# A change to a kernel

A Trainium2 kernel in raw Bass. Each change is traced through the code before it is run; then its result is given, and at the end why.

## The inputs

From the reference program:

~~~python
kernel_name = 'mk_conv_preact_d1_conv_nhwc768_9e1717'
_drawn_inputs = setup_inputs
def setup_inputs(seed: int = 0):
    np.random.seed(seed)
    _w = jnp.asarray
    def _rec_inputs():
        import jax
        import jax.numpy as jnp
        _gk = jax.random.key(seed)
        x = -0.0001538 + 1 * jax.random.normal(jax.random.fold_in(_gk, 1), (8, 32, 32, 768), jnp.float32)
        return x
    x = _rec_inputs()
    def _L0_conv_setup():
        import jax, jax.numpy as jnp
        import numpy as np
        B, Hs, Ws, DIM = (8, 32, 32, 768)
        NH, HD = (12, 64)
        def get_rel_pos(size, rel_pos):
            coords = jnp.arange(size)[:, None] - jnp.arange(size)[None, :] + (size - 1)
            return rel_pos[coords]
        key = jax.random.key(seed)
        ks = jax.random.split(key, 7)
        inv = 1.0 / np.sqrt(DIM)
        return {'x': jax.random.normal(ks[0], (B, Hs, Ws, DIM), jnp.float32), 'qkv_w': jax.random.normal(ks[1], (3 * DIM, DIM), jnp.float32) * inv, 'qkv_b': jax.random.normal(ks[2], (3 * DIM,), jnp.float32) * 0.02, 'proj_w': jax.random.normal(ks[3], (DIM, DIM), jnp.float32) * inv, 'proj_b': jax.random.normal(ks[4], (DIM,), jnp.float32) * 0.02, 'rel_pos_h': jax.random.normal(ks[5], (2 * Hs - 1, HD), jnp.float32) * 0.02, 'rel_pos_w': jax.random.normal(ks[6], (2 * Ws - 1, HD), jnp.float32) * 0.02}
    _L0_conv_all = _L0_conv_setup()
    _L0_conv_in = {k: v for k, v in _L0_conv_all.items() if k in ('qkv_w', 'qkv_b', 'proj_w', 'proj_b', 'rel_pos_h', 'rel_pos_w', )}
    del _L0_conv_all
    return {
        "x": x,
        "L0_conv_qkv_w": _L0_conv_in["qkv_w"],
        "L0_conv_qkv_b": _L0_conv_in["qkv_b"],
        "L0_conv_proj_w": _L0_conv_in["proj_w"],
        "L0_conv_proj_b": _L0_conv_in["proj_b"],
        "L0_conv_rel_pos_h": _L0_conv_in["rel_pos_h"],
        "L0_conv_rel_pos_w": _L0_conv_in["rel_pos_w"],
    }
def setup_inputs(seed=0):
    import zlib
    import numpy as np
    out = dict(_drawn_inputs(seed))
    spreads = {}
    factors = {'L0_conv_qkv_b': 2.739,
     'L0_conv_proj_b': 2.841,
     'L0_conv_rel_pos_h': 3.294,
     'L0_conv_rel_pos_w': 2.838}
    for name, (base, spread) in spreads.items():
        noise = np.random.default_rng([zlib.crc32(name.encode()), seed]).standard_normal(out[name].shape)
        drawn = base * np.exp(spread * noise) if base else spread * noise
        out[name] = jnp.asarray(drawn.astype(out[name].dtype))
    for name, factor in factors.items():
        out[name] = (out[name] * factor).astype(out[name].dtype)
    return out
~~~

## The kernel

This version passes the check below. Parts that the changes do not touch are left out, as marked.

~~~python
from contextlib import ExitStack
import numpy as np
import concourse.bass as bass
from concourse import mybir
F32 = mybir.dt.float32
F32R = mybir.dt.float32r
ACT = mybir.ActivationFunctionType
ALU = mybir.AluOpType
AX_X = mybir.AxisListType.X
P = 128
B, HS, WS, C = 8, 32, 32, 768
T = HS * WS
HALF = T // 2
QUAD = P // 4
NH, D = 12, 64
NPAIR = NH // 2
NIT = B * NPAIR
CB = C // P
KB = T // P
# ... lines 20 to 24 left out
def positive(value):
    return not isinstance(value, int) or value > 0
def words(ap):
    return ap.bitcast(F32)
def project_qkv(nc, x_t, w_t, bias_cols, group_mean, qk_hi, qk_lo, v_rows):
    QK = 2 * CB
    VN = C // 2
    VG = 2 * (HALF // P)
    NG = QK + VG
    BANKS, SLOTS = 5, 4
    with ExitStack() as ctx:
        sb = lambda name, shape, dt: ctx.enter_context(nc.sbuf_tensor(name, shape, dt))
        sem = lambda name: ctx.enter_context(nc.semaphore(name))
# ... lines 38 to 58 left out
        ps = ctx.enter_context(nc.psum_tensor("ps_qkv", [P, BANKS, HALF], F32))
# ... lines 60 to 63 left out
        w_hi_done = sem("w_hi_done")
# ... lines 65 to 84 left out
        def _(sp):
# ... lines 86 to 101 left out
            def image(i, last):
                for h in range(2):
# ... lines 104 to 117 left out
                    for g in range(VG):
                        sp.wait_ge(v_out, VG + n * VG + g + 1)
                        kb, c = h * (HALF // P) + g // 2, g % 2
                        dst = v_rows[i, c * (NPAIR // 2):(c + 1) * (NPAIR // 2), :, kb, :].rearrange("j p d -> p j d")
# ... lines 122 to 130 left out
        def _(act):
# ... lines 132 to 175 left out
        def _(pool):
# ... lines 177 to 180 left out
        def _(dve):
# ... lines 182 to 188 left out
            def statistics(i):
                base = 1 + i * STEPS
                first = isinstance(i, int) and i == 0
# ... lines 192 to 224 left out
            def image(i, last):
                normalise(2 * i + 1, 1, i)
                for h in range(2):
# ... lines 228 to 230 left out
                    for g in range(QK):
                        s = g % SLOTS
                        first = isinstance(n, int) and n == 0
# ... lines 234 to 256 left out
        def _(pe):
# ... lines 258 to 260 left out
            def image(i, last):
                for h in range(2):
                    n = 2 * i + h
                    pe.wait_ge(x_lo_done, n + 1)
                    for g in range(NG):
# ... lines 266 to 269 left out
                        else:
                            before = g - BANKS - QK if g >= BANKS else g - BANKS
                            pe.wait_ge(v_out, VG + n * VG + before + 1)
                        if g < QK:
                            out = ps[:, g % BANKS, :]
                            cols = slice(g * P, (g + 1) * P)
# ... lines 276 to 280 left out
                        else:
# ... lines 282 to 284 left out
                            cols = slice(2 * C + c * VN, 2 * C + (c + 1) * VN)
                            for k in range(CB):
                                a = [(x_hi, w_hi), (x_hi, w_lo), (x_lo, w_hi)]
                                for j, (x, w) in enumerate(a):
                                    last_mm = nc.tensor.matmul(out, x[:, h, k, toks], w[:, k, cols],
                                                               start=(k == 0 and j == 0), stop=(k == CB - 1 and j == 2))
                        last_mm.then_inc(group_done, 1)
                        first = isinstance(n, int) and n == 0
                        if h == 0 and not last and g == (QK + 5 if first else QK - 2):
                            group_average(gmean_ps, part_mean, moments[:, :], i + 1)
                        if h == 0 and not last and g == (QK + 7 if first else QK + 2):
# ... lines 296 to 298 left out
            group_average(gvar_ps, part_var, spread[:, 0:2], 0)
            pe.wait_ge(q_lo_done, 3)
            image(0, False)
# ... lines 302 to 315 stand in the diff
        sem = lambda name: ctx.enter_context(nc.semaphore(name))
        two = lambda name, shape, dt: [sb(f"{name}{i}", shape, dt) for i in range(2)]
        q_pair = [sb(f"q_pair{i}", [P, 2, T], F32R) for i in range(3)]
        k_crossed = two("k_crossed", [P, 2, T], F32R)
        q_biased = two("q_biased", [P, 2, T], F32R)
        k_biased = two("k_biased", [P, 2, T], F32R)
        q_max, k_max = ([shared[:, (2 * a + s) * 2 * T:(2 * a + s + 1) * 2 * T].rearrange("p (e t) -> p e t", e=2)
                         for s in range(2)] for a in range(2))
        q_local = two("q_local", [P, NVAR, HALF], F32R)
        k_local = sb("k_local", [P, 2 * P], F32R)
        v = two("v", [P, KB, P], F32)
        table_hi = sb("table_hi", [P, P], F32R)
# ... lines 328 to 333 stand in the diff
        den = sb("den", [P, HALF], F32)
        den_cols = sb("den_cols", [P, 2 * T // P], F32)
        rec_cols = sb("rec_cols", [P, 2 * T // P], F32)
        rec = sb("rec", [P, T], F32)
        o = sb("o", [P, T], F32)
        ones = sb("ones", [P, D], F32)
# ... lines 340 to 342 left out
        mx_t = sb("mx_t", [2 * KB, P], F32R)
        ps_s = pb("ps_s", [P, 2, T])
        ps_o = pb("ps_o", [P, T])
# ... lines 346 to 357 stand in the diff
        w_hi_done, w_lo_done = sem("w_hi_done2"), sem("w_lo_done")
        k_copied, q_copied = sem("k_copied"), sem("q_copied")
        tile_done, max_done, max_ready, max_t_ps, max_t_done = (
            sem(n) for n in ("tile_done", "max_done", "max_ready", "max_t_ps", "max_t_done"))
        wp_in = [sem(f"wp_in{i}") for i in range(4)]
        wp_hi_done, wp_lo_done = sem("wp_hi_done"), sem("wp_lo_done")
        s_done, exp_done, pv_done = sem("s_done"), sem("exp_done"), sem("pv_done")
        sums = [sem("sum0"), sem("sum1")]
        den_done, den_out, rec_small, raw_out, o_done = (
            sem(n) for n in ("den_done", "den_out", "rec_small", "raw_out", "o_done"))
        block = ctx.enter_context(nc.Block())
        SCORES = 2 * KB
# ... lines 370 to 390 stand in the diff
            for n in range(3):
                pair(n, n)
            with engine.Fori(0, NIT // 6 - 1) as j:
                for i in range(6):
                    pair(6 * j + 3 + i, (3 + i) % 6)
            for n in range(NIT - 3, NIT):
                pair(n, n % 6)
        def last_in_bank(bank, t):
            return max((i for i in range(t) if BANK[i] == bank), default=None)
        def offs_bank(n, c):
# ... lines 401 to 408 stand in the diff
        def _(sp):
            both = lambda src, n: src[n].rearrange("(e p) t -> p e t", e=2)
            def load_pair(n, u):
                sp.dma_start(words(q_pair[u][own[0], :, :]), both(q_hi_d, n)).then_inc(pair_in, 16)
                sp.dma_start(words(q_pair[u][own[1], :, :]), both(q_lo_d, n)).then_inc(pair_in, 16)
            def load_crossed(n, s):
                sp.dma_start(words(k_crossed[s][own[0], :, :]), both(k_lo_d, n)).then_inc(crossed_in, 16)
                sp.dma_start(words(k_crossed[s][own[1], :, :]), both(k_hi_d, n)).then_inc(crossed_in, 16)
            def load_w_high(n, s):
                sp.wait_ge(w_hi_done, 2 * (n + 1))
# ... lines 419 to 469 stand in the diff
            def load_wp(k):
                sp.dma_start(wp_slots[k % 4], proj_w_t[k * P:(k + 1) * P, :]).then_inc(wp_in[k % 4], 16)
            sp.wait_ge(memsets, 1)
            for a, table in enumerate(rel_tables):
                for e in range(2):
                    sp.dma_start(offs[own[e], 0, a * D:a * D + NREL], table).then_inc(tables_in, 16)
            load_pair(0, 0)
            load_max_operands(0, 0)
            sp.dma_start(raw[w_rows, :], one_hots[HS:]).then_inc(consts_in, 16)
            sp.dma_start(raw[top_rows, :], one_hots[0:HS]).then_inc(consts_in, 16)
            sp.dma_start(rec[w_rows, :], one_hots[HS:]).then_inc(consts_in, 16)
            sp.dma_start(rec[top_rows, :], one_hots[HS:]).then_inc(consts_in, 16)
            sp.dma_start(o[:, 0:2 * P], local_hots).then_inc(consts_in, 16)
            sp.dma_start(ident[:, :], identity).then_inc(consts_in, 16)
# ... lines 484 to 499 stand in the diff
            load_max_rows(0, 0)
            def pair(n, i):
                s = i % 2
                more = before(n, NIT - 2)
                if positive(SCORES * n):
                    sp.wait_ge(s_done, SCORES * n)
                if more:
                    load_pair(n + 2, (i + 2) % 3)
                if before(n, NIT - 1):
                    load_crossed(n + 1, 1 - s)
                    load_local(n + 1, 1 - s)
                    load_w_high(n + 1, 1 - s)
                    if positive(KB * n):
                        sp.wait_ge(pv_done, KB * n)
                    load_v(n + 1, 1 - s)
                if more:
                    sp.wait_ge(tile_done, TILES * (n + 1))
                    sp.wait_ge(k_copied, n + 1)
# ... lines 518 to 534 stand in the diff
                    for k in range(4, CB):
                        sp.wait_ge(wp_lo_done, k - 3)
                        load_wp(k)
                if before(n, NIT - 1):
                    load_max_rows(n + 1, 1 - s)
            pairs(sp, pair)
            store_o(NIT - 2)
            store_o(NIT - 1)
            sp.wait_ge(o_stored, 16 * NIT)
        @block.gpsimd
        def _(pool):
            nc.gpsimd.memset(offs[:, 0, 0:P], 0.0).then_inc(memsets, 1)
            nc.gpsimd.memset(ones[:, :], 1.0).then_inc(memsets, 1)
            nc.gpsimd.memset(mx[:, :], 0.0).then_inc(memsets, 1)
            def w_low(n, s, e):
# ... lines 550 to 556 stand in the diff
                w_low(0, 0, e)
                pool.wait_ge(w_lo_done, e + 1)
            def pair(n, i):
                if before(n, NIT - 1):
                    if positive(n):
                        for e in range(2):
                            pool.wait_ge(sums[e], (KB - 1) * n)
                    for e in range(2):
                        w_low(n + 1, 1 - i % 2, e)
                        pool.wait_ge(w_lo_done, 2 * (n + 1) + e + 1)
                for kb in range(1, KB):
                    for e in range(2):
                        pool.wait_ge(exp_done, SCORES * n + 2 * kb + e + 1)
                        if kb == 1:
                            if positive(n):
                                pool.wait_ge(den_done, n)
                            nc.gpsimd.tensor_tensor(prob_sum[:, e, :], prob[:, e, 0, :], prob[:, e, 1, :], ALU.add).then_inc(sums[e], 1)
                        else:
                            pool.wait_ge(sums[e], (KB - 1) * n + kb - 1)
                            nc.gpsimd.tensor_tensor(prob_sum[:, e, :], prob_sum[:, e, :], prob[:, e, kb % SLOTS, :],
# ... lines 577 to 579 left out
        def _(act):
            act.wait_ge(tables_in, 16 * 4)
            nc.scalar.activation(table_hi[:, :], offs[:, 0, 0:P], ACT.Identity).then_inc(table_hi_done, 1)
            act.wait_ge(tables_done, 1)
            def copy_offs(n, c):
# ... lines 585 to 594 stand in the diff
                if positive(n):
                    act.wait_ge(o_done, n)
                nc.scalar.activation(raw[:, :], ps_o[:, :], ACT.Identity).then_inc(raw_out, 1)
            def copy_k(n, s):
                act.wait_ge(max_in, MAX_IN * (n + 1))
                if positive(SCORES * (n - 1)):
                    act.wait_ge(s_done, SCORES * (n - 1))
                nc.scalar.activation(k_biased[s][own[0], :, :], words(k_max[s][own[0], :, :]), ACT.Identity).then_inc(k_copied, 1)
            def copy_q(n, s, u):
                act.wait_ge(pair_in, 32 * (n + 1))
                if positive(SCORES * (n - 1)):
# ... lines 606 to 621 stand in the diff
            for s in range(2):
                for e in range(2):
                    nc.scalar.activation(k_max[s][own[1], e, :], raw[own[1], :], ACT.Identity).then_inc(max_hots, 1)
# ... lines 625 to 627 left out
            for c in range(4):
                copy_offs(1, c)
            w_high(1, 1)
            def exp(n, kb, e):
                act.wait_ge(s_done, SCORES * n + 2 * kb + e + 1)
                if positive(KB * n + kb - SLOTS + 1):
# ... lines 634 to 636 left out
                nc.scalar.activation(prob[:, e, kb % SLOTS, :], ps_s[:, e, :], ACT.Exp).then_inc(exp_done, 1)
            def pair(n, i):
# ... lines 639 to 647 stand in the diff
                    if kb == 0 and positive(n):
# ... lines 649 to 656 stand in the diff
                        w_high(n + 2, s)
            pairs(act, pair)
            copy_output(NIT - 1)
        @block.vector
        def _(dve):
            dve.wait_ge(table_hi_done, 1)
            nc.vector.tensor_tensor(table_lo[:, :], offs[:, 0, 0:P], words(table_hi[:, :]), ALU.subtract).then_inc(tables_done, 1)
            def h_low(n, c):
                e, half, bank = c // 2, c % 2, offs_bank(n, c)
# ... lines 666 to 672 stand in the diff
                dve.wait_ge(tile_done, TILES * n + t + 1)
                if t == 0 and positive(n):
                    dve.wait_ge(max_ready, n)
                nc.vector.reduce_max(half_max[:, t:t + 1], aux[:, BANK[t] * HALF:(BANK[t] + 1) * HALF], AX_X).then_inc(max_done, 1)
            def negate_max(n):
                dve.wait_ge(max_done, TILES * (n + 1))
                if positive(n):
# ... lines 680 to 682 left out
                if positive(n):
                    dve.wait_ge(max_first_in, 16 * n)
                    dve.wait_ge(max_rest_in, 16 * (NVAR - 1) * n)
# ... lines 686 to 704 left out
            for c in range(4):
                h_low(1, c)
            for u in range(2 * KB):
                dve.wait_ge(tile_done, 2 * (u + 1))
                nc.vector.reduce_max(half_max[:, 2 * u:2 * u + 2], ps_s[:, u % 2, :].rearrange("p (h t) -> p h t", h=2),
                                     AX_X).then_inc(max_done, 2)
            dve.wait_ge(memsets, MEMSETS)
            negate_max(0)
            def pair(n, i):
                more = before(n, NIT - 2)
                last = isinstance(n, int) and n == NIT - 1
                def tiles(first, end):
                    if before(n, NIT - 1):
                        for t in range(first, end):
# ... lines 719 to 733 stand in the diff
                    negate_max(n + 1)
                if positive(n):
# ... lines 736 to 742 stand in the diff
                        dve.wait_ge(wp_hi_done, k + 1)
                        nc.vector.tensor_tensor(wp_lo[:, k, :], wp_slots[k % 4], words(wp_hi[:, k, :]),
                                                ALU.subtract).then_inc(wp_lo_done, 1)
            pairs(dve, pair)
            dve.wait_ge(den_done, NIT)
            nc.vector.reciprocal(rec[:, :], aux[:, :]).then_inc(last_rec, 1)
            dve.wait_ge(last_rec, 1)
            dve.wait_ge(raw_out, NIT)
            dve.wait_ge(o_stored, 16 * (NIT - 1))
            nc.vector.tensor_tensor(o[:, :], raw[:, :], rec[:, :], ALU.mult).then_inc(o_done, 1)
        @block.tensor
        def _(pe):
            def offsets(n, c, u):
                pe.wait_ge(pair_in, 32 * (n + 1))
                e, half, bank = c // 2, c % 2, offs_bank(n, c)
                cols, at = slice(half * HALF, (half + 1) * HALF), slice(bank * HALF, (bank + 1) * HALF)
                if isinstance(n, int) and n < 2:
                    if 4 * n + c >= 2:
# ... lines 761 to 768 stand in the diff
                e, qb, half = t // (2 * KB), t // 2 % KB, t % 2
                if t == 0:
                    pe.wait_ge(max_in, MAX_IN * (n + 1))
                    pe.wait_ge(w_hi_done, 2 * (n + 1))
                    pe.wait_ge(max_t_done, n)
# ... lines 774 to 785 stand in the diff
                mm.then_inc(tile_done, 1)
            def transpose_max(n):
                pe.wait_ge(max_ready, n + 1)
                nc.tensor.transpose(aux[:, 0:P], mx[:, :], ident[:, :]).then_inc(max_t_ps, 1)
            def local_scores(n, s, kb):
                if kb == 0:
                    pe.wait_ge(local_in, LOCAL_IN * (n + 1))
                    pe.wait_ge(max_first_in, 16 * (n + 1))
                if kb == 2:
                    pe.wait_ge(max_rest_in, 16 * (NVAR - 1) * (n + 1))
                if positive(SCORES * n + 2 * kb):
                    pe.wait_ge(exp_done, SCORES * n + 2 * kb)
                keys = slice(kb % 2 * P, (kb % 2 + 1) * P)
# ... lines 799 to 805 stand in the diff
                if kb == 0 and e == 0:
                    if j == 0:
                        pe.wait_ge(crossed_in, 32 * (n + 1))
# ... lines 809 to 815 stand in the diff
                    cols = slice(half * HALF, (half + 1) * HALF)
                    mm = nc.tensor.matmul(ps_s[:, e, cols], k[:, e, keys], q[:, e, cols], start=False, stop=(j == 1))
                if j == 1:
                    mm.then_inc(s_done, 1)
            def values(n, s, kb):
                pe.wait_ge(exp_done, SCORES * n + 2 * kb + 2)
                if kb == 0:
                    pe.wait_ge(v_in, 16 * (n + 1))
                    if positive(n):
                        pe.wait_ge(raw_out, n)
                for half in range(2):
                    for e in range(2):
                        cols = slice(half * HALF, (half + 1) * HALF)
                        mm = nc.tensor.matmul(ps_o[own[e], cols], v[s][:, kb, own[e]], prob[:, e, kb % SLOTS, cols],
# ... lines 830 to 840 stand in the diff
                    for half in range(2):
                        for e in range(2):
                            cols = slice(half * HALF, (half + 1) * HALF)
                            mm = nc.tensor.matmul(aux[own[e], cols], ones[:, :], prob_sum[:, e, cols], start=True, stop=True)
# ... lines 845 to 851 stand in the diff
            for n in range(2):
                for c in range(4):
                    offsets(n, c, n)
# ... lines 855 to 857 left out
            pe.wait_ge(max_in, MAX_IN)
            pe.wait_ge(w_hi_done, 2)
            for u in range(2 * KB):
                e, qb = u // KB, u % KB
                if u >= 2:
                    pe.wait_ge(max_done, 2 * (u - 1))
                for half in range(2):
                    cols = slice(half * HALF, (half + 1) * HALF)
                    mm = nc.tensor.matmul(ps_s[:, u % 2, cols], q_max[0][:, e, qb * P:(qb + 1) * P], k_max[0][:, e, cols],
                                          start=True, stop=True)
                mm.then_inc(tile_done, 2)
            pe.wait_ge(offs_out, 16)
            pe.wait_ge(h_lo_out, 8)
            transpose_max(0)
            pe.wait_ge(max_done, TILES)
            local_scores(0, 0, 0)
            def step(n, i, kb):
                s = i % 2
                t = FIRST_TILE[kb]
                more = before(n, NIT - 2)
                def fill(place):
                    nonlocal t
                    if before(n, NIT - 1):
                        for at, _ in TILE_AT[kb]:
# ... lines 882 to 889 stand in the diff
                scores(n, i, 0, kb, 0)
                fill(1)
# ... lines 892 to 899 left out
                elif positive(n):
                    values(n - 1, 1 - s, KB - 1)
                if kb == 1 and positive(n):
# ... lines 903 to 913 left out
def project_out(nc, x_t, o_pairs, w_hi, w_lo, v_bias_cols, bias_cols, out_t):
    with ExitStack() as ctx:
        sb = lambda name, shape, dt: ctx.enter_context(nc.sbuf_tensor(name, shape, dt))
        sem = lambda name: ctx.enter_context(nc.semaphore(name))
# ... lines 918 to 924 left out
        ps = ctx.enter_context(nc.psum_tensor("ps_y", [P, CB, HALF], F32))
# ... lines 926 to 933 left out
        def _(sp):
            def load_o(i, h):
                cols = slice(h * HALF, (h + 1) * HALF)
                sp.dma_start(o_raw[:, h], o_pairs[i].rearrange("j p t -> p j t")[:, :, cols]).then_inc(o_in[h], 16)
            def load_x(i, h):
                cols = slice(h * HALF, (h + 1) * HALF)
# ... lines 940 to 963 left out
        def _(act):
# ... lines 965 to 978 left out
        def _(dve):
# ... lines 980 to 1007 left out
        def _(pe):
            def image(i, first):
                for h in range(2):
                    n = 2 * i + h
                    pe.wait_ge(o_lo_done, n + 1)
                    for g in range(CB):
                        if not (first and h == 0):
                            pe.wait_ge(y_done, (n - 1) * CB + g + 1)
                        cols = slice(g * P, (g + 1) * P)
                        for k in range(CB):
                            for j, (w, o) in enumerate(((w_hi, o_hi), (w_hi, o_lo), (w_lo, o_hi))):
                                mm = nc.tensor.matmul(ps[:, g, :], w[:, k, cols], o[:, h, k, :],
                                                      start=(k == 0 and j == 0), stop=(k == CB - 1 and j == 2))
                        mm.then_inc(block_done, 1)
            image(0, True)
            with pe.Fori(1, B) as i:
                image(i, False)
def build(nc, io):
    scratch = lambda name, shape: nc.dram_tensor(name, shape, F32, kind="Internal").ap()
# ... lines 1027 to 1033 stand in the diff
    project_qkv(nc, io["x_t"], io["qkv_w_t"], io["qk_bias"], io["group_mean"],
                [by_image(a) for a in qk_hi], [by_image(a) for a in qk_lo],
                v_d.rearrange("(i j) p k d -> i j p k d", j=NPAIR))
    with ExitStack() as ctx:
# ... lines 1038 to 1044 stand in the diff
    q = np.arange(P) // PER_GROUP
# ... lines 1046 to 1055 stand in the diff
def kernel(x, L0_conv_qkv_w, L0_conv_qkv_b, L0_conv_proj_w, L0_conv_proj_b, L0_conv_rel_pos_h, L0_conv_rel_pos_w):
    import concourse.bacc as bacc
    from concourse.bass_utils import run_bass_kernel_spmd
    cols = lambda v: np.ascontiguousarray(np.asarray(v).reshape(-1, P).T)
    qkv_b = np.asarray(L0_conv_qkv_b)
    arrays = {
        "x_t": np.ascontiguousarray(np.asarray(x).reshape(B, T, C).transpose(0, 2, 1)),
        "qkv_w_t": np.ascontiguousarray(np.asarray(L0_conv_qkv_w).T),
        "proj_w_t": np.ascontiguousarray(np.asarray(L0_conv_proj_w).T),
# ... lines 1065 to 1071 stand in the diff
    nc = bacc.Bacc("TRN2", target_bir_lowering=False, num_devices=1)
    io = {n: nc.dram_tensor(n, a.shape, F32, kind="ExternalInput").ap() for n, a in arrays.items()}
    io["out_t"] = nc.dram_tensor("out_t", (B, C, T), F32, kind="ExternalOutput").ap()
    build(nc, io)
    result = run_bass_kernel_spmd(nc, [arrays], core_ids=[0])
    out = result.results[0]["out_t"]
    return np.ascontiguousarray(out.transpose(0, 2, 1)).reshape(B, HS, WS, C)
~~~

## The check

Each version is built for the chip and then run in the instruction-level simulator with its race detector on. The run must end, and the outputs must be finite and agree with the reference within bounds. A version can fail by a data race, a semaphore race, a deadlock, NaN or inf, wrong values, a read of memory that it has not written, or a refusal by the build. The simulator fills memory that was never written with NaN and refuses most reads of bytes that still belong to an earlier tile.

## Change 1, to the kernel above

~~~diff
--- before.py
+++ after.py
@@ -302,14 +302,13 @@
             with pe.Fori(1, B - 1) as i:
                 image(i, False)
             image(B - 1, True)
-def attend(nc, qk_hi, qk_lo, v_pairs, rel_tables, one_hots, local_hots, identity, h_scratch, w_scratch, den_scratch,
+def attend(nc, qk_hi, qk_lo, v_pairs, rel_tables, one_hots, local_hots, identity, h_scratch, h_shifted, w_scratch, den_scratch,
            rec_scratch, o_pairs, proj_w_t, shared):
     q_hi_d, k_hi_d = qk_hi
     q_lo_d, k_lo_d = qk_lo
     SLOTS = 4
     NVAR = HS // 8
     LOCAL = 17
-    HROWS = 2 * (D + HS - 1)
     with ExitStack() as ctx:
         sb = lambda name, shape, dt: ctx.enter_context(nc.sbuf_tensor(name, shape, dt))
         pb = lambda name, shape: ctx.enter_context(nc.psum_tensor(name, shape, F32))
@@ -328,6 +327,7 @@
         table_lo = sb("table_lo", [P, P], F32R)
         offs = sb("offs", [P, 2, T], F32)
         offs_low = sb("offs_low", [P, 2, T], F32)
+        by_column = lambda rows: rows.rearrange("p e t -> p (e t)").rearrange("p (w e h) -> p e h w", w=WS, e=2)
         prob = sb("prob", [P, 2, SLOTS, T], F32)
         prob_sum = sb("prob_sum", [P, 2, T], F32)
         raw = sb("raw", [P, T], F32)
@@ -346,12 +346,13 @@
         aux = pb("aux", [P, T])
         own = [slice(0, D), slice(D, P)]
         w_rows, top_rows = slice(D, D + WS), slice(D + WS, P)
-        w_raw = offs_low[w_rows, :, :]
+        offs_w, w_raw = by_column(offs[own[1], :, :]), by_column(offs_low[w_rows, :, :])
+        h_stored = [sem("h_stored0"), sem("h_stored1")]
         last_rec = sem("last_rec")
         tables_in, table_hi_done, tables_done = sem("tables_in"), sem("table_hi_done"), sem("tables_done")
         consts_in, max_hots, w_hots, memsets = sem("consts_in"), sem("max_hots"), sem("w_hots"), sem("memsets")
-        pair_in, crossed_in, local_in, max_in, w_in, offs_stored, max_first_in, max_rest_in, v_in, o_stored = (
-            sem(n) for n in ("pair_in", "crossed_in", "local_in", "max_in", "w_in", "offs_stored", "max_first_in",
+        pair_in, crossed_in, local_in, max_in, w_in, w_stored, h_shifted_done, max_first_in, max_rest_in, v_in, o_stored = (
+            sem(n) for n in ("pair_in", "crossed_in", "local_in", "max_in", "w_in", "w_stored", "h_shifted", "max_first_in",
                              "max_rest_in", "v_in", "o_stored"))
         den_stored, den_in, rec_stored, rec_in = (sem(n) for n in ("den_stored", "den_in", "rec_stored", "rec_in"))
         offs_done, offs_out, h_lo_out = sem("offs_done"), sem("offs_out"), sem("h_lo_out")
@@ -370,21 +371,20 @@
         TILES = 2 * 2 * KB
         TILE_AT = (((0, 0), (1, 1), (2, 0), (3, 1), (4, 0)),
                    ((0, 0), (1, 1), (3, 1)),
-                   ((0, 1), (1, 0), (2, 1), (4, 1)),
-                   ((0, 1), (1, 0), (2, 1), (4, 1)),
-                   ((0, 1), (1, 0), (2, 1), (4, 1)),
+                   ((1, 1), (3, 1)),
+                   ((0, 1), (2, 1), (4, 1)),
                    ((0, 1), (1, 0), (2, 1), (3, 0), (4, 1), (4, 0)),
-                   ((0, 0), (0, 1), (1, 0), (2, 1), (3, 0), (4, 1)),
+                   ((0, 1), (0, 0), (1, 1), (2, 0), (3, 1), (4, 0)),
+                   ((0, 1), (0, 0), (1, 1), (2, 0), (3, 1), (4, 0), (4, 1)),
                    ())
-        OFFS_STEP = (1, 2, 3, 4)
-        OFFS_PLACE = (2, 4, 4, 4)
+        OFFS_AT = ((1, 2), (2, 0), (2, 4), (3, 3))
         PER_STEP = [len(at) for at in TILE_AT]
         FIRST_TILE = [sum(PER_STEP[:kb]) for kb in range(KB + 1)]
         BANK = [bank for at in TILE_AT for _, bank in at]
         MEMSETS = 3
         LOCAL_IN = 16 * 4
         MAX_IN = 16 * 3
-        OFFS_STORED = 16 * 6
+        H_SHIFTED = 16 * 4
         wp_slots = [offs[:, 0, 0:C], offs[:, 1, 0:C], offs_low[:, 0, 0:C], offs_low[:, 1, 0:C]]
         wp_hi, wp_lo = (shared[:, i * CB * C:(i + 1) * CB * C].rearrange("p (k n) -> p k n", k=CB) for i in range(2))
         def pairs(engine, pair):
@@ -401,8 +401,6 @@
             return c % 2 if isinstance(n, int) and n < 2 else 0
         def before(n, end):
             return not isinstance(n, int) or n < end
-        def by_column(ap):
-            return ap.rearrange("p (w h) -> p h w", h=HS)
         def by_row(ap):
             return ap.rearrange("p (h w) -> p h w", w=WS)
         @block.sync
@@ -419,51 +417,43 @@
                 sp.dma_start(words(q_biased[s][top_rows, :, :]), words(q_max[s][w_rows, :, :])).then_inc(w_in, 16)
             def load_v(n, s):
                 sp.dma_start(v[s][:, :, :], v_pairs[n]).then_inc(v_in, 16)
-            def store_offs(n, s, e):
+            def store_h(n, s, e):
                 sp.wait_ge(offs_out, 8 * n + 4 * (e + 1))
-                sp.dma_start(w_scratch[s, e], offs[own[1], e, :]).then_inc(offs_stored, 16)
+                sp.dma_start(h_scratch[s, e, 0], offs[own[0], e, :]).then_inc(h_stored[e], 16)
                 sp.wait_ge(h_lo_out, 4 * n + 2 * (e + 1))
-                for low, src in enumerate((offs, offs_low)):
-                    dst = bass.AP(h_scratch.tensor, ((2 * s + e) * HROWS + low) * T, [[2 * T, D], [2 * T + WS, HS], [1, WS]])
-                    sp.dma_start(dst, by_row(src[own[0], e, :])).then_inc(offs_stored, 16)
+                sp.dma_start(h_scratch[s, e, 1], offs_low[own[0], e, :]).then_inc(h_stored[e], 16)
+            def store_w(n, s):
+                sp.dma_start(w_scratch[s], offs[own[1], :, :].rearrange("p e t -> p (e t)")).then_inc(w_stored, 16)
+            def shift_h(n, s, e):
+                sp.wait_ge(h_stored[e], 32 * (n + 1))
+                for low in range(2):
+                    src = bass.AP(h_scratch.tensor, ((2 * s + e) * 2 + low) * D * T, [[T, HS], [T + WS, HS], [1, WS]])
+                    dst = h_shifted[s, e].rearrange("(j low) t -> low j t", low=2)[low]
+                    sp.dma_start(dst.rearrange("j (a b) -> j a b", b=WS), src).then_inc(h_shifted_done, 16)
             def load_max_operands(n, s):
                 sp.dma_start(words(q_max[s][own[0], :, :]), both(q_hi_d, n)).then_inc(max_in, 16)
                 sp.dma_start(words(k_max[s][own[0], :, :]), both(k_hi_d, n)).then_inc(max_in, 16)
             def load_h_high(n, s):
-                sp.wait_ge(offs_stored, OFFS_STORED * (n + 1))
-                src = bass.AP(h_scratch.tensor, (2 * s * HROWS + 2 * (HS - 1)) * T, [[2 * T, HS], [HROWS * T, 2], [1, T]])
+                sp.wait_ge(h_shifted_done, H_SHIFTED * (n + 1))
+                src = h_shifted[s].rearrange("e (j low) t -> low j e t", low=2)[0]
                 sp.dma_start(words(q_max[s][top_rows, :, :]), src).then_inc(max_in, 16)
             def load_w(n, s):
-                for e in range(2):
-                    src = bass.AP(w_scratch.tensor, (2 * s + e) * D * T, [[T, WS], [T + HS, WS], [1, HS]])
-                    sp.dma_start(w_raw[:, e, :].rearrange("p (a b) -> p a b", b=HS), src).then_inc(w_in, 16)
+                sp.wait_ge(w_stored, 16 * (n + 1))
+                src = bass.AP(w_scratch.tensor, s * D * 2 * T, [[2 * T, WS], [2 * T + 2 * HS, WS], [1, 2 * HS]])
+                dst = offs_low[w_rows, :, :].rearrange("p e t -> p (e t)").rearrange("p (w b) -> p w b", b=2 * HS)
+                sp.dma_start(dst, src).then_inc(w_in, 16)
             def load_local(n, s):
                 for g in range(4):
                     e, half = g // 2, g % 2
                     rows = slice(32 * g, 32 * g + LOCAL - 1)
-                    src = bass.AP(h_scratch.tensor, ((2 * s + e) * HROWS + 2 * (HS - 1)) * T + half * HALF,
-                                  [[T, LOCAL - 1], [(LOCAL - 1) * T, NVAR], [1, HALF]])
+                    src = h_shifted[s, e].rearrange("(v r) t -> r v t", v=NVAR)[:, :, half * HALF:(half + 1) * HALF]
                     sp.dma_start(words(q_local[s][rows, :, :]), src).then_inc(local_in, 16)
             def load_max_rows(n, s):
                 sp.wait_ge(max_t_done, n + 1)
                 src = words(mx_t[:, :])
-                for var in range(NVAR):
+                for var in reversed(range(NVAR)):
                     dst = words(q_local[s][LOCAL - 1:P:32, var, :]).rearrange("p (a b) -> p a b", b=P)
-                    sp.dma_start(dst, src).then_inc(max_rest_in if var else max_first_in, 16)
-            def reshape_denominators(n):
-                sp.wait_ge(den_out, n + 1)
-                sp.dma_start(den_scratch.rearrange("e (h t) -> (e h) t", h=2), den[0:P:QUAD, :]).then_inc(den_stored, 16)
-                sp.wait_ge(den_stored, 16 * (n + 1))
-                sp.dma_start(den_cols[:, :], den_scratch.rearrange("e (p j) -> (e p) j", j=2 * T // P)).then_inc(den_in, 16)
-            def spread_reciprocals(n):
-                sp.wait_ge(rec_small, n + 1)
-                sp.dma_start(rec_scratch.rearrange("e (p j) -> (e p) j", j=2 * T // P), rec_cols[:, :]).then_inc(rec_stored, 16)
-                if positive(n):
-                    sp.wait_ge(o_done, n)
-                sp.wait_ge(rec_stored, 16 * (n + 1))
-                for e in range(2):
-                    src = bass.AP(rec_scratch.tensor, e * T, [[0, D], [1, T]])
-                    sp.dma_start(rec[own[e], :], src).then_inc(rec_in, 16)
+                    sp.dma_start(dst, src).then_inc(max_first_in if var == NVAR - 1 else max_rest_in, 16)
             def store_o(n):
                 sp.wait_ge(o_done, n + 1)
                 sp.dma_start(o_pairs[n], o[:, :]).then_inc(o_stored, 16)
@@ -484,16 +474,22 @@
             sp.wait_ge(pair_in, 32)
             load_pair(1, 1)
             for e in range(2):
-                store_offs(0, 0, e)
+                store_h(0, 0, e)
+            store_w(0, 0)
+            for e in range(2):
+                shift_h(0, 0, e)
+            load_w(0, 0)
             load_h_high(0, 0)
-            load_w(0, 0)
             load_local(0, 0)
             load_crossed(0, 0)
             load_w_high(0, 0)
             load_v(0, 0)
             load_max_operands(1, 1)
             for e in range(2):
-                store_offs(1, 1, e)
+                store_h(1, 1, e)
+            store_w(1, 1)
+            for e in range(2):
+                shift_h(1, 1, e)
             load_h_high(1, 1)
             sp.wait_ge(w_lo_done, 2)
             load_w(1, 1)
@@ -518,17 +514,15 @@
                     load_max_operands(n + 2, s)
                 if positive(n - 1):
                     store_o(n - 2)
-                if positive(n):
-                    reshape_denominators(n - 1)
                 if more:
-                    store_offs(n + 2, s, 0)
-                if positive(n):
-                    spread_reciprocals(n - 1)
-                if more:
-                    store_offs(n + 2, s, 1)
-                    load_h_high(n + 2, s)
+                    store_h(n + 2, s, 0)
+                    shift_h(n + 2, s, 0)
+                    store_h(n + 2, s, 1)
+                    store_w(n + 2, s)
                     sp.wait_ge(w_lo_done, 2 * (n + 2))
                     load_w(n + 2, s)
+                    shift_h(n + 2, s, 1)
+                    load_h_high(n + 2, s)
                 if isinstance(n, int) and n == NIT - 1:
                     for k in range(4):
                         load_wp(k)
@@ -550,7 +544,7 @@
                 pool.wait_ge(w_hi_done, 2 * n + e + 1)
                 if positive(SCORES * (n - 1)):
                     pool.wait_ge(s_done, SCORES * (n - 1))
-                nc.gpsimd.tensor_tensor(by_row(q_biased[s][w_rows, e, :]), by_column(w_raw[:, e, :]),
+                nc.gpsimd.tensor_tensor(by_row(q_biased[s][w_rows, e, :]), w_raw[:, e],
                                         words(by_row(q_max[s][w_rows, e, :])), ALU.subtract).then_inc(w_lo_done, 1)
             pool.wait_ge(memsets, MEMSETS)
             for e in range(2):
@@ -585,10 +579,11 @@
                 e, half, bank = c // 2, c % 2, offs_bank(n, c)
                 act.wait_ge(offs_done, 4 * n + c + 1)
                 if half == 0 and positive(n):
-                    act.wait_ge(offs_stored, OFFS_STORED * n)
+                    act.wait_ge(h_stored[e], 32 * n)
+                    act.wait_ge(w_stored, 16 * n)
                 cols, at = slice(half * HALF, (half + 1) * HALF), slice(bank * HALF, (bank + 1) * HALF)
                 nc.scalar.activation(offs[own[0], e, cols].bitcast(F32R), aux[own[0], at], ACT.Identity).then_inc(offs_out, 1)
-                nc.scalar.activation(by_column(offs[own[1], e, :])[:, half * HS // 2:(half + 1) * HS // 2, :],
+                nc.scalar.activation(offs_w[:, e, half * HS // 2:(half + 1) * HS // 2, :],
                                      by_row(aux[own[1], at]), ACT.Identity).then_inc(offs_out, 1)
             def copy_output(n):
                 act.wait_ge(pv_done, KB * (n + 1))
@@ -606,16 +601,32 @@
                     act.wait_ge(s_done, SCORES * (n - 1))
                 nc.scalar.activation(q_biased[s][own[0], :, :], words(q_pair[u][own[0], :, :]), ACT.Identity).then_inc(q_copied, 1)
             def w_high(n, s):
-                act.wait_ge(w_in, 16 * (3 * n + 2))
+                act.wait_ge(w_in, 32 * n + 16)
                 if positive(n - 1):
                     act.wait_ge(tile_done, TILES * (n - 1))
                 for e in range(2):
-                    nc.scalar.activation(by_row(q_max[s][w_rows, e, :]), by_column(w_raw[:, e, :]), ACT.Identity).then_inc(w_hi_done, 1)
+                    nc.scalar.activation(by_row(q_max[s][w_rows, e, :]), w_raw[:, e], ACT.Identity).then_inc(w_hi_done, 1)
             def copy_denominators(n):
                 act.wait_ge(den_done, n + 1)
                 if positive(n):
                     act.wait_ge(den_stored, 16 * n)
-                nc.scalar.activation(den[:, :], aux[:, 0:HALF], ACT.Identity).then_inc(den_out, 1)
+                nc.scalar.activation(den[:, :], aux[:, HALF:T], ACT.Identity).then_inc(den_out, 1)
+            def store_denominators(n):
+                act.wait_ge(den_out, n + 1)
+                act.dma_start(den_scratch.rearrange("e (h t) -> (e h) t", h=2), den[0:P:QUAD, :]).then_inc(den_stored, 16)
+            def load_denominators(n):
+                act.wait_ge(den_stored, 16 * (n + 1))
+                act.dma_start(den_cols[:, :], den_scratch.rearrange("e (p j) -> (e p) j", j=2 * T // P)).then_inc(den_in, 16)
+            def store_reciprocals(n):
+                act.wait_ge(rec_small, n + 1)
+                act.dma_start(rec_scratch.rearrange("e (p j) -> (e p) j", j=2 * T // P), rec_cols[:, :]).then_inc(rec_stored, 16)
+            def spread_reciprocals(n):
+                if positive(n):
+                    act.wait_ge(o_done, n)
+                act.wait_ge(rec_stored, 16 * (n + 1))
+                for e in range(2):
+                    src = bass.AP(rec_scratch.tensor, e * T, [[0, D], [1, T]])
+                    act.dma_start(rec[own[e], :], src).then_inc(rec_in, 16)
             for c in range(4):
                 copy_offs(0, c)
             act.wait_ge(consts_in, 16 * 6)
@@ -639,9 +650,13 @@
                 s = i % 2
                 more = before(n, NIT - 2)
                 for kb in range(KB):
+                    if kb == 2 and more:
+                        copy_offs(n + 2, 1)
                     exp(n, kb, 0)
                     if kb == 1 and more:
                         copy_offs(n + 2, 0)
+                    if kb == 3 and positive(n):
+                        load_denominators(n - 1)
                     exp(n, kb, 1)
                     if kb == 0 and before(n, NIT - 1):
                         copy_k(n + 1, 1 - s)
@@ -649,8 +664,13 @@
                         copy_output(n - 1)
                     if kb == 1 and positive(n):
                         copy_denominators(n - 1)
-                    if kb in OFFS_STEP[1:] and more:
-                        copy_offs(n + 2, OFFS_STEP.index(kb))
+                        store_denominators(n - 1)
+                    if kb in (2, 3) and more:
+                        copy_offs(n + 2, kb)
+                    if kb == 4 and positive(n):
+                        store_reciprocals(n - 1)
+                    if kb == 5 and positive(n):
+                        spread_reciprocals(n - 1)
                     if kb == 5 and before(n, NIT - 1):
                         copy_q(n + 1, 1 - s, (i + 1) % 3)
                     if kb == 6 and more:
@@ -666,7 +686,7 @@
                 cols, at = slice(half * HALF, (half + 1) * HALF), slice(bank * HALF, (bank + 1) * HALF)
                 dve.wait_ge(offs_out, 8 * n + 2 * c + 1)
                 if half == 0 and positive(n):
-                    dve.wait_ge(offs_stored, OFFS_STORED * n)
+                    dve.wait_ge(h_stored[e], 32 * n)
                 nc.vector.tensor_tensor(offs_low[own[0], e, cols].bitcast(F32R), aux[own[0], at], offs[own[0], e, cols],
                                         ALU.subtract).then_inc(h_lo_out, 1)
             def row_max(n, t):
@@ -719,15 +739,22 @@
                             row_max(n + 1, t)
                 for kb in range(KB):
                     first, end = FIRST_TILE[kb], FIRST_TILE[kb + 1]
-                    if kb == OFFS_STEP[0]:
+                    if kb == 1:
                         tiles(first, first + 2)
                         if more:
                             h_low(n + 2, 0)
                         tiles(first + 2, end)
+                    elif kb == 2:
+                        tiles(first, first + 1)
+                        if more:
+                            h_low(n + 2, 1)
+                        tiles(first + 1, end)
+                        if more:
+                            h_low(n + 2, 2)
                     else:
                         tiles(first, end)
-                        if kb in OFFS_STEP and more:
-                            h_low(n + 2, OFFS_STEP.index(kb))
+                        if kb == 3 and more:
+                            h_low(n + 2, 3)
                     if kb == 3 and positive(n):
                         invert_denominators(n - 1)
                 if before(n, NIT - 1):
@@ -736,7 +763,7 @@
                     normalise(n - 1)
                 if last:
                     dve.wait_ge(k_copied, NIT)
-                    dve.wait_ge(w_in, 48 * NIT)
+                    dve.wait_ge(w_in, 32 * NIT)
                     for k in range(CB):
                         dve.wait_ge(wp_in[k % 4], 16 * (k // 4 + 1))
                         nc.vector.tensor_copy(wp_hi[:, k, :], wp_slots[k % 4]).then_inc(wp_hi_done, 1)
@@ -761,8 +788,12 @@
                         pe.wait_ge(offs_out, 8 * n + 2 * (c - 1))
                         pe.wait_ge(h_lo_out, 4 * n + c - 1)
                 else:
-                    behind = last_in_bank(0, FIRST_TILE[OFFS_STEP[c]] + sum(at[0] <= OFFS_PLACE[c] for at in TILE_AT[OFFS_STEP[c]]))
+                    step, place = OFFS_AT[c]
+                    behind = last_in_bank(0, FIRST_TILE[step] + sum(at < place for at, _ in TILE_AT[step]))
                     pe.wait_ge(max_done, TILES * (n - 1) + behind + 1)
+                    if c > 0:
+                        pe.wait_ge(offs_out, 8 * n + 2 * c)
+                        pe.wait_ge(h_lo_out, 4 * n + c)
                 nc.tensor.matmul(aux[:, at], table_hi[:, :], q_pair[u][:, e, cols], start=True, stop=False)
                 nc.tensor.matmul(aux[:, at], table_lo[:, :], q_pair[u][:, e, cols], start=False, stop=True).then_inc(offs_done, 1)
             def max_tile(n, s, t, place, kb):
@@ -774,12 +805,11 @@
                 behind = last_in_bank(BANK[t], t)
                 if behind is not None:
                     pe.wait_ge(max_done, TILES * n + behind + 1)
-                if kb == 2 and BANK[t] == 0 and positive(n - 1):
+                if t == FIRST_TILE[2] and positive(n - 1):
                     pe.wait_ge(den_out, n - 1)
-                if kb - 1 in OFFS_STEP[1:] and BANK[t] == 0 and before(n, NIT - 1):
-                    c = OFFS_STEP.index(kb - 1)
-                    pe.wait_ge(offs_out, 8 * (n + 1) + 2 * (c + 1))
-                    pe.wait_ge(h_lo_out, 4 * (n + 1) + c + 1)
+                if t == FIRST_TILE[4] + 1 and before(n, NIT - 1):
+                    pe.wait_ge(offs_out, 8 * (n + 2))
+                    pe.wait_ge(h_lo_out, 4 * (n + 2))
                 bank = slice(BANK[t] * HALF, (BANK[t] + 1) * HALF)
                 mm = nc.tensor.matmul(aux[:, bank], q_max[s][:, e, qb * P:(qb + 1) * P],
                                       k_max[s][:, e, half * HALF:(half + 1) * HALF], start=True, stop=True)
@@ -799,7 +829,7 @@
                 for g in range(4):
                     rows = slice(32 * g, 32 * g + LOCAL)
                     nc.tensor.matmul(ps_s[:, g // 2, g % 2 * HALF:(g % 2 + 1) * HALF], k_local[rows, keys],
-                                     q_local[s][rows, kb // 2, :], start=True, stop=False)
+                                     q_local[s][rows, NVAR - 1 - kb // 2, :], start=True, stop=False)
             def scores(n, i, e, kb, j):
                 s = i % 2
                 keys = slice(kb * P, (kb + 1) * P)
@@ -809,7 +839,7 @@
                     else:
                         pe.wait_ge(k_copied, n + 1)
                         pe.wait_ge(q_copied, n + 1)
-                        pe.wait_ge(w_in, 16 * 3 * (n + 1))
+                        pe.wait_ge(w_in, 32 * (n + 1))
                         pe.wait_ge(w_lo_done, 2 * (n + 1))
                 k, q = ((k_crossed[s], q_pair[i % 3]), (k_biased[s], q_biased[s]))[j]
                 for half in range(2):
@@ -830,11 +860,8 @@
                                               start=(kb == 0), stop=(kb == KB - 1))
                 mm.then_inc(pv_done, 1)
             def denominators(n):
-                if before(n, NIT - 3):
-                    pe.wait_ge(offs_out, 8 * (n + 3) + 2)
-                    pe.wait_ge(h_lo_out, 4 * (n + 3) + 1)
-                elif n == NIT - 3:
-                    pe.wait_ge(max_done, TILES * (n + 2) + last_in_bank(0, FIRST_TILE[2]) + 1)
+                if before(n, NIT - 2):
+                    pe.wait_ge(max_done, TILES * (n + 2) + FIRST_TILE[2])
                 for e in range(2):
                     pe.wait_ge(sums[e], (KB - 1) * (n + 1))
                 if isinstance(n, int) and n == NIT - 1:
@@ -845,7 +872,7 @@
                 else:
                     for g in range(4):
                         cols = slice(g % 2 * HALF, (g % 2 + 1) * HALF)
-                        mm = nc.tensor.matmul(aux[g * QUAD:(g + 1) * QUAD, 0:HALF], ones[:, 0:QUAD], prob_sum[:, g // 2, cols],
+                        mm = nc.tensor.matmul(aux[g * QUAD:(g + 1) * QUAD, HALF:T], ones[:, 0:QUAD], prob_sum[:, g // 2, cols],
                                               start=True, stop=True)
                 mm.then_inc(den_done, 1)
             pe.wait_ge(tables_done, 1)
@@ -882,8 +909,9 @@
                             if at == place:
                                 max_tile(n + 1, 1 - s, t, place, kb)
                                 t += 1
-                    if more and kb in OFFS_STEP and OFFS_PLACE[OFFS_STEP.index(kb)] == place:
-                        offsets(n + 2, OFFS_STEP.index(kb), (i + 2) % 3)
+                    for c in range(4):
+                        if more and OFFS_AT[c] == (kb, place):
+                            offsets(n + 2, c, (i + 2) % 3)
                 if kb == KB - 1 and before(n, NIT - 1):
                     transpose_max(n + 1)
                 fill(0)
@@ -1027,7 +1055,8 @@
     qk_hi = [scratch(f"{n}_hi_d", (NIT, P, T)) for n in "qk"]
     qk_lo = [scratch(f"{n}_lo_d", (NIT, P, T)) for n in "qk"]
     v_d = scratch("v_d", (NIT, P, KB, P))
-    h_scratch, w_scratch = scratch("h_d", (2, 2, 2 * (D + HS - 1), T)), scratch("w_d", (2, 2, D, T))
+    h_scratch, h_shifted = scratch("h_d", (2, 2, 2, D, T)), scratch("h_shifted_d", (2, 2, 2 * HS, T))
+    w_scratch = scratch("w_d", (2, D, 2 * T))
     den_scratch, rec_scratch = scratch("den_d", (2, T)), scratch("rec_d", (2, T))
     o_d = scratch("o_d", (NIT, P, T))
     by_image = lambda ap: ap.rearrange("(i j) p t -> i (j p) t", j=NPAIR)
@@ -1038,7 +1067,7 @@
         shared = ctx.enter_context(nc.sbuf_tensor("shared", [P, 2 * CB * C], F32R))
         wp_hi, wp_lo = (shared[:, i * CB * C:(i + 1) * CB * C].rearrange("p (k n) -> p k n", k=CB) for i in range(2))
         attend(nc, qk_hi, qk_lo, v_d, (io["rel_h_t"], io["rel_w_t"]), io["one_hots"], io["local_hots"], io["identity"],
-               h_scratch, w_scratch, den_scratch, rec_scratch, o_d, io["proj_w_t"], shared)
+               h_scratch, h_shifted, w_scratch, den_scratch, rec_scratch, o_d, io["proj_w_t"], shared)
         project_out(nc, io["x_t"], o_d.rearrange("(i j) p t -> i j p t", j=NPAIR), wp_hi, wp_lo, io["v_bias"],
                     io["proj_bias"], io["out_t"])
 def shape_constants():
@@ -1046,10 +1075,10 @@
     token = np.arange(T)
     j = np.arange(HS)[:, None]
     row, key = np.arange(P)[:, None] % 32, np.arange(2 * P)[None, :]
-    near = row // 2 == key // WS
+    near = row // 2 == 7 - key // WS
     return {
         "group_mean": (q[:, None] == q[None, :]).astype(np.float32) / PER_GROUP,
-        "one_hots": np.concatenate([j == token // WS, WS - 1 - j == token % WS]).astype(np.float32),
+        "one_hots": np.concatenate([HS - 1 - j == token // WS, WS - 1 - j == token % WS]).astype(np.float32),
         "local_hots": np.where(row < 16, near, row == 16).astype(np.float32),
         "identity": np.eye(P, dtype=np.float32),
     }
@@ -1065,7 +1094,7 @@
         "qk_bias": cols(qkv_b[:2 * C]),
         "v_bias": cols(qkv_b[2 * C:]),
         "proj_bias": cols(L0_conv_proj_b),
-        "rel_h_t": np.ascontiguousarray(np.asarray(L0_conv_rel_pos_h).T[:, ::-1]),
+        "rel_h_t": np.ascontiguousarray(np.asarray(L0_conv_rel_pos_h).T),
         "rel_w_t": np.ascontiguousarray(np.asarray(L0_conv_rel_pos_w).T),
         **shape_constants(),
     }
~~~

### Trace

1. The hunks in diff order.
- `attend` gains `h_shifted`; `HROWS` goes.
- `by_column` becomes a lambda over `(w e h)`; `offs_w` and `w_raw` use it.
- `offs_stored` splits into `h_stored[0..1]`, `w_stored`, `h_shifted_done`.
- `TILE_AT` is redrawn; `OFFS_AT` replaces step and place.
- SP: `store_h`, `store_w`, `shift_h`, one-DMA `load_w`, reversed `load_max_rows`; the denominator DMAs leave SP.
- Pool `w_low`: new view. ACT: new waits, `den` read from aux bank 1, four DMA helpers.
- DVE and PE: new interleave, bank guards, `NVAR - 1 - kb // 2`, denominators in `HALF:T`.
- DRAM shapes, one-hots, `near` and the `rel_h_t` order change.

2. Height values. Formerly scratch row d+h was read at 31+j, so d = 31+j-h, and the reversed table gave rel[31+h-j] with j = key row. Now `src` has `[[T, HS], [T + WS, HS], [1, WS]]`, so d = j+h, and the table is plain. The hot row is `HS - 1 - j == token // WS`, j = 31-kh, giving rel[h+31-kh]. The same value results. Largest d is 62, below 64.

3. Local variants. Row r of variant v has j = 8v + r//2. For kb//2 = V the key row is 8V+k', so j = 8(3-V) + (7-k'). The code picks `NVAR - 1 - kb // 2` and `7 - key // WS`; these agree. Does kb 0 wait for the right max row? It reads variant 3, and `max_first_in if var == NVAR - 1` sends variant 3 to `max_first_in`. The other three go to `max_rest_in`, 48 per pair, as waited at kb 2.

4. Width values. ACT writes offset w*64 + e*32 + h. `load_w` reads `[[2 * T, WS], [2 * T + 2 * HS, WS], [1, 2 * HS]]`: row p+w, block w. The destination is 32 partitions by 32 by 64 = 2048 elements. `w_raw[:, e]` is [32, h, w], matching `by_row(q_max...)`. The base `s * D * 2 * T` fits shape (2, D, 2T).

5. Shapes of the height loads. `h_shifted[s]` rearranged is [32, 2, 1024] for `top_rows`; locally it is [16, 4, 512]. Both match their destinations. Each name is written before its read: `load_h_high` waits 64*(n+1), and `load_local(n)` follows it on SP.

6. `w_in` counts. The order is w(0), wh(0), w(1), wh(1), w(2)... so w(n) completes 32n+16 and wh(n) 32n+32, the values waited by `w_high`, `scores` and the final DVE wait. Could w(1) fill the count meant for wh(0)? The Trainium skill warns that DMAs sharing a semaphore can do that. The same pair of DMAs was in the previous version: `load_w(1, 1)` came behind the `w_lo_done` 2 wait there too. Here the order of issue of these two DMAs is the same, so likely no new exposure arises, though hardware order is not proved.

7. Reuse of scratch. `store_h(n+2)` waits `offs_out` 8(n+2)+4. That needs PE `offsets(n+2, ...)`, which PE issues after `local_scores(n)` waited `local_in`; so `h_shifted[s]` has been read. `h_scratch[s]` was read by shifts that `load_h_high(n)` awaited. `w_scratch[s]` was read before `w_high(n)` passed `w_in`. ACT rewrites `offs` after `h_stored[e]` 32n and `w_stored` 16n; DVE rewrites `offs_low` after `h_stored[e]` 32n, which includes its store. The interleaved e=0 half needs the whole old W store gone, and `w_stored` covers both e.

8. Tile table. Counts 5, 3, 2, 3, 6, 6, 7 sum to 32; `FIRST_TILE` is 0, 5, 8, 10, 13, 19, 25, 32, 32. Bank 0 in kb 1 holds t5; t6 to t13 are all bank 1; t14 is bank 0. Each offsets chunk computes `behind` = 5. Chunks 1 to 3 also wait the preceding `offs_out` 8n+2c and `h_lo_out` 4n+c. t14 is `FIRST_TILE[4] + 1`, and waits 8(n+2) with n = pair+1: exactly all four chunks of pair+2.

9. Denominators in bank 1. They wait `TILES * (n + 2) + FIRST_TILE[2]`; for pair 1 that is 64+8, so t0..t7 of pair 2 were reduced. Is t7 issued before this? It sits at place 3, and the lines that call `fill(2)` onward are left out; the printed order puts `denominators` after `values`, and the left-out lines are not guessed at. t8 then waits `den_out` n-1 = pair. In pair NIT-1 no tiles remain, and `transpose_max` had already waited for every maximum. The final write of both banks waits `sums`, which needs exps issued on ACT after `copy_denominators`; ScalarE is strict FIFO.

10. Progress through pair n. PE kb 1: t5, t6, chunk 0, t7. DVE: two tiles, `h_low` 0, t7. ACT copies chunk 0 between the exps. PE kb 2: chunk 1 first; ACT takes it before exp(2,0), which PE issues scores for later. DVE: t8, `h_low` 1, t9, `h_low` 2. t8 needs `den_out`, produced by ACT at the end of kb 1. PE kb 3: t10, t11, chunk 3, t12; DVE: three tiles, then `h_low` 3. No wait looks forward on its own engine.

11. ACT DMAs. Does a DMA read an unfinished activation? `store_denominators` waits `den_out`. `load_denominators` waits `den_stored`; DVE inverts at kb 3; `store_reciprocals` waits `rec_small` at kb 4; spreading waits `o_done` and `rec_stored` at kb 5. `copy_output(n-1)` already needed `o_done` n-1, so no new stall. `den_cols` is reloaded after `rec_small`; `rec_cols` is rewritten only after a load issued behind the `rec_stored` wait; `rec_scratch` only after DVE's `normalise` consumed the earlier `rec`. These are plain copies, legal from ACT.

12. Waits removed from SP: `den_out`, `rec_small`, `o_done`, `den_stored`, `rec_stored`. What did they protect? Possibly `load_wp` over `offs_low`, read by `w_low(NIT-1)`. SP still waits `s_done` SCORES*(NIT-1). Pool runs `w_low(NIT-1)` before pair NIT-2's sums; whether late exps await those sums lies in left-out lines, yet prob has 4 slots for 8 blocks, so a slot guard against Pool must exist for reuse. `store_o(NIT-3)` adds another wait. The offs stores were awaited by `shift_h` and `load_w`.

13. Does moving `load_w` before `shift_h(n+2, s, 1)` hang? It waits `w_lo_done` 2(n+2), from Pool's first work in pair n, which needs `w_hi_done` from ACT kb 6 of pair n-1. Nothing there awaits `h_shifted_done` of n+2.

14. Weighing. No fault appears. The riskiest new access is the denominator matmul into aux bank 1, closed by `pe.wait_ge(max_done, TILES * (n + 2) + FIRST_TILE[2])` before it and by `if t == FIRST_TILE[2]` with `den_out` after it. Residual risk lies in the unseen `fill` placement and the shared `w_in`. The forecast is a pass.

Verdict before the run: it passes the check (chance of passing: 86 in 100).

### Result

The version failed with a semaphore race.

~~~text
SemaphoreRace: SP (I-4011) increments semaphore 147:max_in from 48 to 64 and is not ordered after Activation (I-5680)'s wait for it >= 48, which can be met by SP (I-4001) (incremented it to 48) and also by this update: on hardware the wait may pass after either.
~~~

## Trying a fix

The message says that SP's update of `max_in` from 48 to 64 is unordered with Activation's wait for 48, which is `copy_k(0, 0)`. Pair 0 makes 48 with two operand DMAs and `load_h_high(0, 0)`; `load_max_operands(1, 1)` makes 64. Formerly `load_w` followed `load_h_high`, so SP's later `w_hi_done` wait covered a DMA behind it. The change put `load_w(0, 0)` first, so that wait proves nothing of `load_h_high`. The pair loop repeats the slip: `load_h_high(n + 2, s)` now trails `load_w(n + 2, s)`, and the next pair issues more operands. A repair can finish all `MAX_IN * n` before pair n's first increment. A wait inside `load_max_operands` mends both places and keeps the new DMA order.

~~~diff
--- before.py
+++ after.py
@@ -432,4 +432,6 @@
                     sp.dma_start(dst.rearrange("j (a b) -> j a b", b=WS), src).then_inc(h_shifted_done, 16)
             def load_max_operands(n, s):
+                if positive(n):
+                    sp.wait_ge(max_in, MAX_IN * n)
                 sp.dma_start(words(q_max[s][own[0], :, :]), both(q_hi_d, n)).then_inc(max_in, 16)
                 sp.dma_start(words(k_max[s][own[0], :, :]), both(k_hi_d, n)).then_inc(max_in, 16)
~~~

Every increment for pair n now follows the arrival of all `MAX_IN * n` counted increments, so the waits in `copy_k` and `max_tile` cannot be met by a later pair. The three DMAs awaited were issued earlier on SP, so no cycle arises; pair 0 skips the wait. The count is 48 per pair in prologue and loop alike. The main risk is a second fault hidden behind the first, such as `w_in` or the reuse of `offs_low` by `load_wp`. Chance of passing: 81 in 100.

The patched version passed the check.

The pass confirms that holding each pair's operand loads until `MAX_IN * n` has arrived closes the race; it was not run on a chip. It is a cure: a later pair can no longer fill an awaited level. The DMA order stays, but SP gives up running ahead of the earlier height load. The try is wrong that the pair loop repeats the slip and that two places need mending. For n >= 1, SP waits `pv_done` KB * n before `load_max_operands(n + 2, s)`. The last of those increments comes from `values(n - 1, 1 - s, KB - 1)`, which TensorE issues in step n behind `fill(0)`, and so behind tile 0 of pair n + 1 and its wait for `max_in` MAX_IN * (n + 2). For n = 0, `load_w(1, 1)` is still issued behind `load_h_high(1, 1)`, and the `w_hi_done` wait in `load_w_high(1, 1)` covers it. The fault is in the preamble, before `load_max_operands(1, 1)`. Issuing `load_h_high(0, 0)` before `load_w(0, 0)` again is another place to mend (not run). No run tested preamble and loop separately.

## Why change 1 failed

An increment that a wait does not count is safe when ordered after that wait, or after the increments the wait counted. The rule agrees with the Trainium skill's DMA page, where two DMAs in flight can fill one count early.

Before the change, the full `w_in` wait in `w_high` stood for the earlier `load_h_high`: by that page an increment lands after its engine's earlier writes, and both transfers cover 32 partitions, so 16 engines. On a chip the first max matmul on TensorE could have read `q_max` rows not yet landed (not run).

The trace in hindsight. Step 13 inspected the moved `load_w(n + 2, s)` only for a hang, and step 1 never listed that `load_h_high` now follows `load_w`, in the preamble as well. Step 5 followed `load_h_high` for its data, never for `max_in`. Step 6 applied the shared-semaphore warning to `w_in` alone.

Listing the increments of `max_in` against `act.wait_ge(max_in, MAX_IN * (n + 1))` shows that for level 48 nothing printed on SP before `load_max_operands(1, 1)` proves either that this wait passed or that its counted DMAs arrived. In the loop, `sp.wait_ge(k_copied, n + 1)` covers `copy_k(n)` but not `copy_k(n + 1)`; from pair 1 on, the `pv_done` wait proves the arrival that `copy_k(n + 1)` needs, through TensorE's own wait for the same level. The patched version supplies the missing proof of arrival in the preamble.

Step 14 is wrong that "No fault appears". It ranked the bank 1 denominators as the riskiest access and named only `w_in` as a shared counter.

To carry over. When a change reorders DMAs on one queue, list for each cumulative semaphore the next increment after every awaited level, and name the wait that proves either that the consumer passed or that all the counted increments arrived; a wait on another semaphore may have been proving it only through the old issue order.
